# A change to a kernel

A Trainium2 kernel in raw Bass. Each change is traced through the code before it is run; then its result is given, and at the end why.

## The inputs

From the reference program:

~~~python
kernel_name = 'mk_flamingo_gated_d1_seqx_r4_9b02d5'
~~~

The reference program's inputs, by name, type and shape:

~~~text
x: float32 [1, 2048, 256]
ctx_1024: float32 [1, 1601, 256]
g_xattn: float32 [1]
g_ffn: float32 [1]
L0_xattn_ln_l_w: float32 [256]
L0_xattn_ln_l_b: float32 [256]
L0_xattn_ln_c_w: float32 [256]
L0_xattn_ln_c_b: float32 [256]
L0_xattn_Wq: float32 [256, 1024]
L0_xattn_Wkv: float32 [256, 2048]
L0_xattn_Wo: float32 [1024, 256]
L0_xattn_bo: float32 [256]
L0_ffn_w_gate: float32 [768, 256]
L0_ffn_w_up: float32 [768, 256]
L0_ffn_w_down: float32 [256, 768]
~~~

## The kernel

This version passes the check below. Parts that the changes do not touch are left out, as marked.

~~~python
from contextlib import ExitStack
import concourse.bass as bass
from concourse import mybir
ALU = mybir.AluOpType
ACT = mybir.ActivationFunctionType
AX_X = mybir.AxisListType.X
F32 = mybir.dt.float32
F32R = mybir.dt.float32r
I16 = mybir.dt.int16
I32 = mybir.dt.int32
U16T = mybir.dt.uint16
P = 128
N, S, DM = 2048, 1601, 256
H, DH = 16, 64
FF = 768
QB = 32
KT = DM // P
PAIRS = H // 2
NB = 512
NBS = N // NB
NT = N // P
ST = -(-S // P)
SLAST = S - (ST - 1) * P
SB = -(-S // NB)
LN3 = ST + NT
SEGS = PAIRS * NBS
WQ0, WT0 = SEGS // 2 - 2, SEGS - NBS
E_BUFS = 6
EPS = 1e-5
CLIP = 11.0
EXP_LO, EXP_HI = 1.6701700790245659e-05, 59874.14171519782
MAGIC = 12582912.0
QMAX = 32767.0
ROOT_MAGIC = 1597463007.0
NEWTON = 3
WMAX = 7.0
U16 = 65536.0
FT = FF // P
WBLK = FF // QB
FC = 2 * NB
FCH = FT * N // FC
def rows_of(st):
    return P if st < ST - 1 else SLAST
def cols_of(b):
    return min(NB, S - b * NB)
class Seg:
    def __init__(self, t0):
        self.t0 = t0
    def count(self, per_segment, c):
        return per_segment * self.t0 + c
    def next(self):
        return Seg(self.t0 + 1)
def segment_jobs(t):
    if t == 0:
        return [(2, ("lT", 1, 0)), (2, ("lT", 1, 1)), (4, ("q", 1)), (5, ("lT", 2, 0)), (6, ("lT", 2, 1)),
                (7, ("k", 1, 0)), (9, ("lT", 3, 0)), (10, ("lT", 3, 1)), (11, ("v", 1, 0))]
    p = t // NBS + 1
    wm = t - WT0
    if t == SEGS - 1:
        return [(2, ("den", t - 1)), (7, ("y", t - 1, 0)), (7, ("y", t - 1, 1))]
    if p < PAIRS:
        jobs = [(0, ("k", p, t % NBS)), (0, ("v", p, t % NBS)), (0, ("q", t + 1))]
        if t >= 2:
            jobs += [(6, ("y", t - 2, 0)), (6, ("y", t - 2, 1))]
        return jobs + [(6, ("den", t - 1))]
    jobs = [(0, ("wT", wm, 0)), (0, ("wT", wm, 1)), (4, ("q", t + 1)), (4, ("den", t - 1)), (6, ("wT", wm, 2))]
    if t == WT0:
        jobs += [(6, ("y", t - 2, 0)), (6, ("y", t - 2, 1))]
    return jobs + [(10, ("y", t - 1, 0)), (10, ("y", t - 1, 1))]
def job_table():
    order = [("cT", b, k) for b in range(SB) for k in range(KT)]
    order += [("lT", 0, k) for k in range(KT)] + [("q", 0)]
    order += [("k", 0, b) for b in range(SB)] + [("v", 0, b) for b in range(SB)]
    for t in range(SEGS):
        order += [key for _, key in segment_jobs(t)]
    order += [("den", SEGS - 1), ("y", SEGS - 1, 0), ("y", SEGS - 1, 1)]
    return {key: n for n, key in enumerate(order)}
JOBS = job_table()
def bank_of(key):
    return JOBS[key] % 2
def place_of(key, seg):
    return JOBS[key] // 2
def attention_ffn(nc, x, ctx_rows, g_xattn, g_ffn, ln_l_w, ln_l_b, ln_c_w, ln_c_b,
                  Wq, Wkv, Wo, bo, w_gate, w_up, w_down, out):
    inv_rows = nc.dram_tensor("inv_rows", (2, NB), F32).ap()
    with ExitStack() as ctx:
        def sb(name, shape, dt=F32, stack=ctx):
            return stack.enter_context(nc.sbuf_tensor(name, shape, dt))
        def sem(name):
            return ctx.enter_context(nc.semaphore(name))
        xacc = sb("xacc", [P, NT, DM])
        z = sb("z", [P, NT, DM])
        ident = sb("ident", [P, P])
        ones = sb("ones", [P, P])
        gates = sb("gates", [P, 2])
        tg = sb("tg", [P, 2])
        cols = sb("cols", [P, 4, KT])
        bo_t = sb("bo_t", [P, DM])
        stats = sb("stats", [P, LN3 + NT, 6])
        mv = sb("mv", [P, LN3 + NT, 2])
        lnt = sb("lnt", [P, 4, LN3 + NT])
        fst = sb("fst", [P, 5, 32])
        wdT = sb("wdT", [P, 2, FT, DM], F32R)
        with ExitStack() as early:
            ctxT = sb("ctxT", [P, KT, S], stack=early)
        wgu = sb("wgu", [P, 2, 2, KT, FF], F32R)
        with ExitStack() as att:
            latT = sb("latT", [P, KT, N], stack=att)
            vb = sb("vb", [P, 2, ST, P], stack=att)
            qb = sb("qb", [P, 2, NB], stack=att)
            kb = [sb(name, [P, ST * P], stack=att) for name in ("kb_even", "kb_odd")]
            e_buf = sb("e_buf", [P, E_BUFS, 2, NB], stack=att)
            acc = sb("acc", [P, 2, 2, NB], stack=att)
            rden = sb("rden", [P, NB], stack=att)
            den_row = sb("den_row", [P, NB], stack=att)
            den_spread = sb("den_spread", [P, NB // DH], stack=att)
            inv_spread = sb("inv_spread", [P, NB // DH], stack=att)
            oT = sb("oT", [P, 2, NB], stack=att)
            wst = sb("wst", [P, 2, 3, KT, P], stack=att)
            wo_raw = sb("wo_raw", [P, 2, DM], stack=att)
            wo_g = sb("wo_g", [P, 2, DM], stack=att)
            wdown1 = sb("wdown1", [P, FF], stack=att)
            wsc = sb("wsc", [P, 6, 3, WBLK], stack=att)
            e_flat = e_buf[:, :, :, :].rearrange("p a b n -> p (a b n)")
            crow = e_flat[:, 0:ST * DM].rearrange("p (t d) -> p t d", d=DM)
        with ExitStack() as ffn:
            fsc = sb("fsc", [P, 5, 4], stack=ffn)
            frow = sb("frow", [1, 5, 4], stack=ffn)
            pre = sb("pre", [1, 5], stack=ffn)
            gt = sb("gt", [P, FT, N], stack=ffn)
            with ExitStack() as first:
                hT = sb("hT", [P, 2, KT, N], F32R, stack=first)
                up = sb("up", [P, FT, N], stack=first)
            ui = sb("ui", [P, FT, N], I16, stack=ffn)
            sb("pad2", [P, (2 * KT * N - FT * N // 2)], stack=ffn)
            ohl = sb("ohl", [P, 2, 2, FT, DM], F32R, stack=ffn)
            oi = sb("oi", [P, 2, FT, DM], I16, stack=ffn)
        zf = z[:, :, :].rearrange("p t d -> p (t d)")
        hi16 = zf[:, 0:N].bitcast(I16)
        sg = zf[:, 0:2 * FC].rearrange("p (a f n) -> p a f n", a=2, f=2)
        gi = zf[:, 2 * FC:3 * FC].bitcast(I16).rearrange("p (a f n) -> p a f n", a=2, f=2)
        su = zf[:, 3 * FC:4 * FC].bitcast(U16T).rearrange("p (a f n) -> p a f n", a=2, f=2)
        wpiece = [zf[:, FF * n:FF * n + FF] for n in range(5)] + [wdown1[:, :]]
        psum = nc.psum_tensor("ps", [P, 8, NB], F32)
        ps = ctx.enter_context(psum)
        ps_s, ps_o, ps_m = ps[:, 0:4, :], ps[:, 4:6, :], ps[:, 6:8, :]
        sc = ps_s.rearrange("p (a h) n -> p a h n", h=2)
        in_ctx, in_x = [sem(f"in_ctx{b}") for b in range(SB)], [sem(f"in_x{b}") for b in range(NBS)]
        in_small, in_w = sem("in_small"), sem("in_w")
        w_loaded = [sem("w_loaded0"), sem("w_loaded1")]
        ident_zero, ident_done = sem("ident_zero"), sem("ident_done")
        dve_chain = sem("dve_chain")
        ctx_norm, lat_norm, lat_root, lat_pool = sem("ctx_norm"), sem("lat_norm"), sem("lat_root"), sem("lat_pool")
        w_inverse, w_scaled, w_round, w_quant = sem("w_inverse"), sem("w_scaled"), sem("w_round"), sem("w_quant")
        tanh_done, wo_scaled, bias_added, bias_scaled = sem("tanh_done"), sem("wo_scaled"), sem("bias_added"), sem("bias_scaled")
        padded = sem("padded")
        job_ready = [sem("job_ready0"), sem("job_ready1")]
        job_taken = [sem("job_taken0"), sem("job_taken1")]
        w_high = sem("w_high")
        scores_ready, exp_done, clip_done, pv_done = sem("scores_ready"), sem("exp_done"), sem("clip_done"), sem("pv_done")
# ... lines 161 to 173 left out
        def await_job(eng, key, seg=None):
            eng.wait_ge(job_ready[bank_of(key)], place_of(key, seg) + 1)
        def await_taken(eng, key, seg=None):
            eng.wait_ge(job_taken[bank_of(key)], place_of(key, seg) + 1)
        def await_all_taken(eng, keys, seg=None):
            for bank in range(2):
                mine = [key for key in keys if bank_of(key) == bank]
                if mine:
                    await_taken(eng, max(mine, key=JOBS.get), seg)
        def segments(eng, run):
            for t in range(SEGS):
                run(Seg(t))
        def chunk(a, e):
            f, b = 2 * (e // NBS), e % NBS
            return a[:, f:f + 2, b * NB:(b + 1) * NB]
        def h_piece(j):
            return hi16[:, j * NB:(j + 1) * NB]
        def f1_place(c):
            m, c = divmod(c, FT * NBS)
            return m, c // (2 * NBS) * 2 + c % 2, c // 2 % NBS
        def w_at(m, part, j):
            if m == 2:
                return wdT[:, part, :, :].rearrange("p f d -> p (f d)")[:, j * NB:(j + 1) * NB]
            return wgu[:, m, part, :, :].rearrange("p k f -> p (k f)")[:, j * NB:(j + 1) * NB]
        def await_ui(eng, e):
            eng.wait_ge((ui_pool, ui_done)[e % 2], e // 2 + 1)
        @block.sync
        def _(sp):
# ... lines 202 to 205 left out
            def load_x(b):
                sp.dma_start(xacc[:, 4 * b:4 * b + 4, :],
                             x[0, b * NB:(b + 1) * NB, :].rearrange("(t p) d -> p t d", p=P)).then_inc(in_x[b], 16)
# ... lines 209 to 214 left out
            def load_pair(p, parity):
                for n, (w, at) in enumerate(((Wq, 0), (Wkv, 0), (Wkv, H * DH))):
                    sp.dma_start(wst[:, parity, n, :, :],
                                 w[:, bass.ds(P * p + at, P)].rearrange("(k q) n -> q k n", q=P)).then_inc(w_loaded[parity], 16)
                sp.dma_start(wo_raw[:, parity, :], Wo[bass.ds(P * p, P), :]).then_inc(w_loaded[parity], 16)
# ... lines 220 to 223 left out
            def load_ffn_weights():
                await_taken(sp, ("lT", NBS - 1, 1))
                for n, w in enumerate((w_gate, w_up)):
                    sp.dma_start(zf[:, n * FT * DM:(n + 1) * FT * DM].rearrange("p (t d) -> p t d", d=DM),
                                 w.rearrange("(t p) d -> p t d", p=P)).then_inc(in_w, 16)
                for n in range(KT):
                    sp.dma_start(wpiece[4 + n], w_down[P * n:P * n + P, :]).then_inc(in_w, 16)
            def turn_denominator(t):
                await_taken(sp, ("den", t))
                if t:
                    sp.wait_ge(inv_done, t)
# ... lines 235 to 243 left out
            def run(seg):
                if seg.t0 == NBS:
                    load_ffn_weights()
                if seg.t0 % NBS == NBS - 1 and (seg.t0 + 5) // NBS < PAIRS:
                    p = (seg.t0 + 5) // NBS
                    await_taken(sp, ("q", seg.t0), seg)
                    sp.wait_ge(wo_scaled, p - 1)
                    load_pair(p, p % 2)
                if 1 <= seg.t0 < WT0:
                    turn_denominator(seg.t0 - 1)
            segments(sp, run)
# ... lines 255 to 276 left out
            def run(seg):
                t0 = seg.t0
                if t0 % NBS == 0:
                    p = t0 // NBS
                    pool.wait_ge(w_loaded[p % 2], (p // 2 + 1) * 64)
                    if t0 > NBS:
                        await_job(pool, ("y", t0 - NBS - 1, 1), seg)
                    pool.tensor_tensor(wo_g[:, p % 2, :], wo_raw[:, p % 2, :], tg[:, 0:1].to_broadcast([P, DM]),
                                       ALU.mult).then_inc(wo_scaled, 1)
            segments(pool, run)
            for e in range(FCH):
                pool.wait_ge(sig_done, e + 1)
                if e >= 2:
                    pool.wait_ge(gs_done, e - 1)
                pool.tensor_scalar(su[:, e % 2, :, :], sg[:, e % 2, :, :], U16, 1.0, ALU.mult, ALU.mult).then_inc(su_done, 1)
            pool.wait_ge(scale_done, 3)
            for e in range(0, FCH, 2):
                pool.tensor_scalar(chunk(ui, e), chunk(up, e), fsc[:, 2, 2:3], 1.0, ALU.mult, ALU.mult).then_inc(ui_pool, 1)
        @block.scalar
        def _(act):
            act.wait_ge(in_small, 16 * 7)
            nc.scalar.activation(tg[:, :], gates[:, :], ACT.Tanh).then_inc(tanh_done, 1)
            def take_T(key, dst, n, w):
                k = key[2]
                await_job(act, key)
                nc.scalar.activation(dst[:, k, key[1] * NB:key[1] * NB + w], ps_m[:, bank_of(key), 0:w], ACT.Identity,
                                     bias=cols[:, n + 1, k:k + 1], scale=cols[:, n, k:k + 1]).then_inc(job_taken[bank_of(key)], 1)
            def q_take(seg, t):
                key = ("q", t)
                await_job(act, key, seg)
                nc.scalar.copy(qb[:, t % 2, :], ps_m[:, bank_of(key), :]).then_inc(job_taken[bank_of(key)], 1)
            def k_take(seg, p, b):
                key, w = ("k", p, b), cols_of(b)
                await_job(act, key, seg)
                nc.scalar.copy(kb[p % 2][:, b * NB:b * NB + w], ps_m[:, bank_of(key), 0:w]).then_inc(job_taken[bank_of(key)], 1)
            def v_take(seg, p, b):
                key = ("v", p, b)
                await_job(act, key, seg)
                if b < SB - 1:
                    nc.scalar.copy(vb[:, p % 2, 4 * b:4 * b + 4, :],
                                   ps_m[:, bank_of(key), :].rearrange("p (t n) -> p t n", n=P)).then_inc(job_taken[bank_of(key)], 1)
                else:
                    if p < 2:
                        act.wait_ge(padded, 3)
                    nc.scalar.copy(vb[0:SLAST, p % 2, ST - 1, :], ps_m[0:SLAST, bank_of(key), 0:P]).then_inc(job_taken[bank_of(key)], 1)
            for b in range(SB):
                for k in range(KT):
                    take_T(("cT", b, k), ctxT, 2, cols_of(b))
            for k in range(KT):
                take_T(("lT", 0, k), latT, 0, NB)
            q_take(None, 0)
            for b in range(SB):
                k_take(None, 0, b)
            for b in range(SB):
                v_take(None, 0, b)
            def w_take(m, j):
                key = ("wT", m, j)
                await_job(act, key)
                nc.scalar.copy(w_at(m, 0, j), ps_m[:, bank_of(key), :]).then_inc(w_high, 1)
            def den_take(seg, t):
                key = ("den", t)
                await_job(act, key, seg)
                if t:
                    act.wait_ge(den_landed, 32 * t)
                nc.scalar.copy(den_row[:, :], ps_m[:, bank_of(key), :]).then_inc(job_taken[bank_of(key)], 1)
            def half_out(seg, t):
                act.wait_ge(pv_done, Seg(t).count(ST, ST))
                if t >= 2:
                    await_job(act, ("y", t - 2, 1), seg)
                nc.scalar.copy(oT[:, t % 2, :], ps_o[:, 0, :]).then_inc(o_half, 1)
            def run(seg):
                t0 = seg.t0
                for st in range(ST):
                    g = ST * t0 + st
                    act.wait_ge(scores_ready, seg.count(ST, st + 1))
                    if g >= E_BUFS:
                        act.wait_ge(pv_done, seg.count(ST, st + 1 - E_BUFS))
                        back = Seg(t0 if st >= E_BUFS else t0 - 1)
                        s0 = max((st - E_BUFS) % ST, 1)
                        act.wait_ge(summed, back.count(ST - 1, s0))
                    nc.scalar.activation(e_buf[:, g % E_BUFS, :, :], sc[:, g % 2, :, :], ACT.Exp,
                                         scale=float(DH) ** -0.5).then_inc(exp_done, 1)
                    p = t0 // NBS + 1
                    if st == 1 and t0 >= 1:
                        half_out(seg, t0 - 1)
                    if t0 == 0:
                        for b, k in {3: [(1, 0)], 4: [(1, 1)], 7: [(2, 0)], 8: [(2, 1)], 11: [(3, 0)], 12: [(3, 1)]}.get(st, []):
                            take_T(("lT", b, k), latT, 0, NB)
                        if st == 5:
                            q_take(seg, 1)
                        if st == 8:
                            k_take(seg, 1, 0)
                        if st == 12:
                            v_take(seg, 1, 0)
                        continue
                    if st == 2 and p < PAIRS:
                        k_take(seg, p, t0 % NBS)
                        v_take(seg, p, t0 % NBS)
                    if st == (2 if p < PAIRS else 6) and t0 + 1 < SEGS:
                        q_take(seg, t0 + 1)
                    if st == 8 and t0 < WT0:
                        den_take(seg, t0 - 1)
                    if WT0 <= t0 < WT0 + 3:
                        for j in {2: (0, 1), 8: (2,)}.get(st, ()):
                            w_take(t0 - WT0, j)
            segments(act, run)
            half_out(Seg(SEGS), SEGS - 1)
            act.wait_ge(scale_done, 1)
            for j in range(KT * NBS):
                k, b = j % KT, j // KT
                if k == 0:
                    act.wait_ge(hT_ready, max(j, 6) + 1)
                    nc.scalar.activation(h_piece(j), ps[:, j, :], ACT.Copy, scale=fsc[:, 0, 2:3]).then_inc(h_int_a, 1)
                act.wait_ge((h_int_a, h_int_v)[k], b + 1)
                nc.scalar.copy(hT[:, 0, k, b * NB:(b + 1) * NB], h_piece(j)).then_inc(h_high, 1)
            half = FT * NBS
            def f1_take(c):
                m, f, b = f1_place(c)
                act.wait_ge(f1_ready, c + 1)
                nc.scalar.copy((gt, up)[m][:, f, b * NB:(b + 1) * NB], ps[:, c % 7, :]).then_inc(f1_out, 1)
            for c in range(half):
                f1_take(c)
            for e in range(FCH):
                f1_take(half + 2 * e)
                f1_take(half + 2 * e + 1)
                if e == 0:
                    act.wait_ge(scale_done, 2)
                    act.wait_ge(h_low, KT * NBS)
                if e >= 2:
                    act.wait_ge(su_done, e - 1)
                    act.wait_ge(gs_done, e - 1)
                nc.scalar.activation(gi[:, e % 2, :, :], chunk(gt, e), ACT.Copy, scale=fsc[:, 1, 2:3]).then_inc(gi_done, 1)
                act.wait_ge(gi_done, e + 1)
                nc.scalar.activation(sg[:, e % 2, :, :], gi[:, e % 2, :, :], ACT.Sigmoid, scale=fsc[:, 1, 1:2]).then_inc(sig_done, 1)
            act.wait_ge(scale_done, 3)
            for e in range(FCH):
                if e >= 2:
                    act.wait_ge(o_done, e - 1)
                nc.scalar.activation(gi[:, e % 2, :, :], chunk(gt, e), ACT.Copy, scale=fsc[:, 3, 2:3]).then_inc(gq_done, 1)
                if e % 2:
                    nc.scalar.activation(chunk(ui, e), chunk(up, e), ACT.Copy, scale=fsc[:, 2, 2:3]).then_inc(ui_done, 1)
            for g in range(NT // 2):
                act.wait_ge(oi_done, g + 1)
                if g >= 2:
                    act.wait_ge(f2_ready, g - 1)
                nc.scalar.copy(ohl[:, g % 2, 0, :, :], oi[:, g % 2, :, :]).then_inc(o_high, 1)
        @block.vector
        def _(dve):
            chain = [0]
            def link(ins):
                chain[0] += 1
                ins.then_inc(dve_chain, 1)
                dve.wait_ge(dve_chain, chain[0])
            def moments(at, src, ready=None):
                for n, a in enumerate(src):
                    if ready and n in ready:
                        dve.wait_ge(ready[n], 16)
                    ins = dve.bn_stats(stats[0:a.shape[0], at + n, :], a)
                link(ins)
                for n, a in enumerate(src):
                    ins = dve.bn_aggr(mv[0:a.shape[0], at + n, :], stats[0:a.shape[0], at + n, :])
                link(ins)
            def inverse_root(*spans):
                for first, end, c1, c0 in spans:
                    ins = dve.tensor_scalar(lnt[:, 0, first:end], mv[:, first:end, 1], c1, c0, ALU.mult, ALU.add)
                link(ins)
                a, y, u = (lnt[:, j, spans[0][0]:spans[-1][1]] for j in range(3))
                link(dve.tensor_scalar(y.bitcast(I32), a.bitcast(I32), 1, None, ALU.logical_shift_right))
                link(dve.tensor_scalar(y.bitcast(I32), y.bitcast(I32), -1.0, ROOT_MAGIC, ALU.mult, ALU.add))
                for _ in range(NEWTON):
                    link(dve.tensor_tensor(u, y, y, ALU.mult))
                    link(dve.scalar_tensor_tensor(out=u, in0=u, scalar=-0.5, in1=a, op0=ALU.mult, op1=ALU.mult))
                    link(dve.scalar_tensor_tensor(out=y, in0=u, scalar=1.5, in1=y, op0=ALU.add, op1=ALU.mult))
            def normalise(at, src, dst, done):
                for n, (a, b) in enumerate(zip(src, dst)):
                    r = a.shape[0]
                    dve.tensor_scalar(b, a, mv[0:r, at + n, 0:1], lnt[0:r, 1, at + n:at + n + 1],
                                      ALU.subtract, ALU.mult).then_inc(done, 1)
            def top(dst, src):
                return dve.tensor_reduce(dst, src, AX_X, ALU.max, apply_absolute_value=True)
            def ffn_norm(b, piece):
                at = LN3 + 4 * b
                rows = [xacc[:, t, :] for t in range(4 * b, 4 * b + 4)]
                if piece == 0:
                    moments(at, rows)
                elif piece == 1:
                    inverse_root((at, at + 4, 1.0, EPS))
                elif piece == 2:
                    normalise(at, rows, [z[:, t, :] for t in range(4 * b, 4 * b + 4)], h_norm)
                else:
                    dve.wait_ge(h_norm, 4 * b + 4)
                    top(fst[:, 0, 2 * b:2 * b + 2], z[:, 4 * b:4 * b + 4, :].rearrange("p (a t) d -> p a (t d)", a=2)).then_inc(h_top, 1)
            link(dve.memset(ones[:, :], 1.0))
            for b in kb:
                dve.memset(b[:, S:ST * P], 0.0).then_inc(padded, 1)
            dve.memset(vb[DH:P, :, ST - 1, :], 0.0).then_inc(padded, 1)
            link(dve.memset(mv[:, ST - 1, :], 1.0))
            crows = [crow[0:rows_of(t), t, :] for t in range(ST)]
            lrows = [xacc[:, t, :] for t in range(NT)]
            waits = {4 * b: in_ctx[b] for b in range(SB)}
            waits[ST] = in_x[0]
            moments(0, crows + lrows[0:4], waits)
            twice = (1.0 + EPS, EPS * EPS)
            inverse_root((0, ST, 1.0, EPS), (ST, ST + 4, *twice))
            normalise(0, crows[0:4], crows[0:4], ctx_norm)
            normalise(4, crows[4:], crows[4:], ctx_norm)
            normalise(ST, lrows[0:4], [z[:, t, :] for t in range(4)], lat_norm)
            moments(ST + 4, lrows[4:], {4 * b: in_x[b + 1] for b in range(NBS - 1)})
            inverse_root((ST + 4, LN3, *twice))
            dve.scalar_tensor_tensor(out=lnt[:, 3, ST + 4:LN3], in0=mv[:, ST + 4:LN3, 0], scalar=-1.0,
                                     in1=lnt[:, 1, ST + 4:LN3], op0=ALU.mult, op1=ALU.mult).then_inc(lat_root, 1)
            def w_scales(w):
                blocks = wpiece[w].rearrange("p (n e) -> p n e", e=QB)
                dve.wait_ge(in_w, 64)
                link(top(wsc[:, w, 0, :], blocks))
                link(dve.tensor_scalar(wsc[:, w, 1, :], wsc[:, w, 0, :], 1.0 / WMAX, 1e-12, ALU.mult, ALU.max))
                dve.reciprocal(wsc[:, w, 2, :], wsc[:, w, 1, :]).then_inc(w_inverse, 1)
            def w_integers(w):
                dve.wait_ge(w_scaled, w + 1)
                dve.tensor_scalar(wpiece[w], wpiece[w], MAGIC, MAGIC, ALU.add, ALU.subtract).then_inc(w_round, 1)
            def w_low(m, j):
                key = ("wT", m, j)
                dve.wait_ge(w_high, 3 * m + j + 1)
                dve.tensor_tensor(w_at(m, 1, j), ps_m[:, bank_of(key), :], w_at(m, 0, j).bitcast(F32),
                                  ALU.subtract).then_inc(job_taken[bank_of(key)], 1)
            def w_multiply(w, row, ready, done):
                blocks = wpiece[w].rearrange("p (n e) -> p n e", e=QB)
                dve.wait_ge(ready, w + 1)
                dve.tensor_tensor(blocks, blocks, wsc[:, w, row, :].unsqueeze(2).to_broadcast([P, WBLK, QB]),
                                  ALU.mult).then_inc(done, 1)
            def add_e(seg, st):
                t0, r = seg.t0, rows_of(st)
                if st == 1:
                    a = e_buf[:, (ST * t0) % E_BUFS, :, :]
                else:
                    a = acc[0:r, t0 % 2, :, :]
                    dve.wait_ge(summed, seg.count(ST - 1, st - 1))
                dve.wait_ge(clip_done, seg.count(ST, st + 1))
                dve.tensor_tensor(acc[0:r, t0 % 2, :, :], a, e_buf[0:r, (ST * t0 + st) % E_BUFS, :, :],
                                  ALU.add).then_inc(summed, 1)
            def add_bias(b):
                dve.wait_ge(bias_scaled, 1)
                dve.wait_ge(lat_pool, NT - 4)
                rows = xacc[:, 4 * b:4 * b + 4, :]
                dve.tensor_tensor(rows, rows, bo_t[:, :].unsqueeze(1).to_broadcast([P, 4, DM]), ALU.add).then_inc(bias_added, 1)
            def invert(seg, t, c):
                bank, w = bank_of(("den", t)), NB // 4
                await_job(dve, ("den", t), seg)
                ins = dve.reciprocal(rden[:, c * w:(c + 1) * w], ps_m[:, bank, c * w:(c + 1) * w])
                if c == 3:
                    ins.then_inc(job_taken[bank], 1)
            def invert_spread(t):
                dve.wait_ge(den_landed, 32 * (t + 1))
                dve.reciprocal(inv_spread[:, :], den_spread[:, :]).then_inc(inv_done, 1)
            def scale_out(seg, t):
                if t < WT0 - 1:
                    dve.wait_ge(inv_landed, 32 * (t + 1))
                else:
                    await_taken(dve, ("den", t), seg)
                dve.wait_ge(o_out, Seg(t).count(1, 1))
                dve.tensor_tensor(oT[:, t % 2, :], oT[:, t % 2, :], rden[:, :], ALU.mult).then_inc(norm_done, 1)
            def join_out(seg, t):
                s = Seg(t)
                dve.wait_ge(o_half, s.count(1, 1))
                dve.tensor_tensor(oT[:, t % 2, :], ps_o[:, 1, :], oT[:, t % 2, :], ALU.add).then_inc(o_out, 1)
            def add_y(seg, t, half):
                key = ("y", t, half)
                n0 = 4 * (t % NBS) + 2 * half
                await_job(dve, key, seg)
                if t < NBS:
                    dve.wait_ge(bias_added, NBS)
                dst = xacc[:, n0:n0 + 2, :]
                dve.tensor_tensor(dst, ps_m[:, bank_of(key), :].rearrange("p (t d) -> p t d", d=DM), dst,
                                  ALU.add).then_inc(job_taken[bank_of(key)], 1)
            def run(seg):
                t0 = seg.t0
                p = t0 // NBS + 1
                for st in range(ST):
                    dve.wait_ge(exp_done, seg.count(ST, st + 1))
                    tile = e_buf[:, (ST * t0 + st) % E_BUFS, :, :]
                    dve.tensor_scalar(tile, tile, EXP_LO, EXP_HI, ALU.max, ALU.min).then_inc(clip_done, 1)
                    if st >= 2:
                        add_e(seg, st - 1)
                    elif st == 0 and t0 >= 1:
                        add_e(Seg(t0 - 1), ST - 1)
                    elif t0 >= 1:
                        join_out(seg, t0 - 1)
                    if t0 == 0 and 4 <= st < 4 + NBS:
                        add_bias(st - 4)
                    last = t0 == SEGS - 1
                    if WT0 <= t0 < WT0 + 3:
                        for j in {3: (0, 1), 8: (2,)}.get(st, ()):
                            w_low(t0 - WT0, j)
                    if st == 8 and 2 <= t0 <= WT0:
                        add_y(seg, t0 - 2, 0)
                        add_y(seg, t0 - 2, 1)
                    if st == 3 and 2 <= t0 <= WT0:
                        scale_out(seg, t0 - 2)
                    if st == 11 and 1 <= t0 < WT0:
                        invert_spread(t0 - 1)
                    for c in ((), range(4))[t0 >= WT0]:
                        if st == (4 if last else 6) + c // 2:
                            invert(seg, t0 - 1, c)
                    if st == (6 if last else 8) and t0 >= WT0:
                        scale_out(seg, t0 - 1)
                    if WQ0 <= t0 < WQ0 + 12 and (t0 - WQ0) % 2 == 0:
                        w = (t0 - WQ0) // 2
                        if st == 3:
                            w_scales(w)
                        if st == 4:
                            w_multiply(w, 2, w_inverse, w_scaled)
                        if st == 5:
                            w_integers(w)
                        if st == 6:
                            w_multiply(w, 1, w_round, w_quant)
                    if st == (9 if last else 12) and t0 >= WT0:
                        add_y(seg, t0 - 1, 0)
                        add_y(seg, t0 - 1, 1)
                    for first, b in {SEGS - 2: [(0, 0)], SEGS - 1: [(4, 1), (9, 2)]}.get(t0, []):
                        if st == first:
                            for half in range(2):
                                await_taken(dve, ("y", SEGS - NBS + b, half))
                        if first <= st < first + 4:
                            ffn_norm(b, st - first)
            segments(dve, run)
            end = Seg(SEGS)
            t = SEGS - 1
            add_e(Seg(t), ST - 1)
            join_out(end, t)
            den_bank, w = bank_of(("den", t)), NB // 2
            await_job(dve, ("den", t))
            dve.wait_ge(o_out, SEGS)
            for half in range(2):
                part = slice(w * half, w * half + w)
                ins = dve.reciprocal(rden[:, part], ps_m[:, den_bank, part])
                if half == 0:
                    link(ins)
                else:
                    ins.then_inc(job_taken[den_bank], 1)
                    await_taken(dve, ("den", t))
                dve.tensor_tensor(oT[:, t % 2, part], oT[:, t % 2, part], rden[:, part], ALU.mult).then_inc(last_norm, 1)
            for half in range(2):
                add_y(end, t, half)
                await_taken(dve, ("y", t, half))
                n = NT - 4 + 2 * half
                moments(LN3 + n, [xacc[:, n, :], xacc[:, n + 1, :]])
            for piece in (1, 2, 3):
                ffn_norm(NBS - 1, piece)
            def scale_of(n, w, pieces, turn):
                top(fsc[:, n:n + w, 0], fst[:, n:n + w, 0:pieces]).then_inc(col_ready, 1)
                dve.wait_ge(colT_ready, turn + 1)
                real, row = pre[:, n:n + w], [frow[:, n:n + w, j] for j in range(4)]
                link(top(row[0], ps[0:1, 7, 0:P * w].rearrange("p (w q) -> p w q", q=P)))
                link(dve.scalar_tensor_tensor(out=row[1], in0=row[0], scalar=1.0 / QMAX, in1=real, op0=ALU.mult, op1=ALU.mult))
                link(dve.tensor_scalar(row[2], row[1], 1e-12, None, ALU.max))
                link(dve.reciprocal(row[3], row[2]))
                dve.tensor_tensor(row[3], row[3], real, ALU.mult).then_inc(max_ready, 1)
                dve.wait_ge(bc_ready, turn + 1)
                dve.tensor_copy(fsc[:, n:n + w, 1:3], ps[:, 7, 0:2 * w].rearrange("p (w q) -> p w q", q=2)).then_inc(scale_done, 1)
                dve.wait_ge(scale_done, turn + 1)
            dve.memset(pre[:, :], 1.0).then_inc(h_top, 1)
            dve.wait_ge(h_top, NBS + 1)
            scale_of(0, 1, 2 * NBS, 0)
            link(dve.tensor_scalar(pre[:, 1:3], pre[:, 1:3], frow[:, 0, 2:3], None, ALU.mult))
            def h_integers(j):
                dve.wait_ge(hT_ready, max(j, 6) + 1)
                dve.tensor_scalar(h_piece(j), ps[:, j, :], fsc[:, 0, 2:3], None, ALU.mult).then_inc(h_int_v, 1)
            h_integers(1)
            for j in range(KT * NBS):
                k, b = j % KT, j // KT
                if k == 0 and b + 1 < NBS:
                    h_integers(j + 3)
                dve.wait_ge(h_high, j + 1)
                dve.tensor_tensor(hT[:, 1, k, b * NB:(b + 1) * NB], h_piece(j),
                                  hT[:, 0, k, b * NB:(b + 1) * NB].bitcast(F32), ALU.subtract).then_inc(h_low, 1)
            pieces = FT * NBS
            def f1_top(m, e):
                dve.wait_ge(f1_out, pieces * m + 2 * e + 2)
                return top(fst[:, 1 + m, 2 * e:2 * e + 2], chunk((gt, up)[m], e))
            for e in range(FCH):
                ins = f1_top(0, e)
            link(ins)
            scale_of(1, 1, pieces, 1)
            link(dve.tensor_scalar(pre[:, 3:4], frow[:, 1, 2:3], 1.0 / U16, None, ALU.mult))
            for e in range(FCH):
                up_top = f1_top(1, e)
                if e == FCH - 1:
                    link(up_top)
                dve.wait_ge(su_done, e + 1)
                dve.tensor_tensor(chunk(gt, e), gi[:, e % 2, :, :], su[:, e % 2, :, :], ALU.mult).then_inc(gs_done, 1)
                if e >= 1:
                    dve.wait_ge(gs_done, e)
                    top(fst[:, 3, 2 * e - 2:2 * e], chunk(gt, e - 1))
            dve.wait_ge(gs_done, FCH)
            link(top(fst[:, 3, pieces - 2:pieces], chunk(gt, FCH - 1)))
            scale_of(2, 2, pieces, 2)
            link(dve.tensor_tensor(pre[:, 4:5], frow[:, 3, 2:3], frow[:, 2, 2:3], ALU.mult))
            for e in range(FCH):
                dve.wait_ge(gq_done, e + 1)
                await_ui(dve, e)
                dve.tensor_tensor(chunk(gt, e), gi[:, e % 2, :, :], chunk(ui, e), ALU.mult).then_inc(o_done, 1)
                if e >= 1:
                    dve.wait_ge(o_done, e)
                    top(fst[:, 4, 2 * e - 2:2 * e], chunk(gt, e - 1))
            dve.wait_ge(o_done, FCH)
            link(top(fst[:, 4, pieces - 2:pieces], chunk(gt, FCH - 1)))
            scale_of(4, 1, pieces, 3)
            link(dve.tensor_tensor(fsc[:, 4, 3:4], fsc[:, 4, 1:2], tg[:, 1:2], ALU.mult))
            def out_integers(g):
                if g >= 2:
                    dve.wait_ge(o_high, g - 1)
                    dve.wait_ge(o_low, g - 1)
                dve.tensor_scalar(oi[:, g % 2, :, :], gt[:, :, DM * g:DM * g + DM], fsc[:, 4, 2:3], None,
                                  ALU.mult).then_inc(oi_done, 1)
            def out_low(g):
                dve.wait_ge(o_high, g + 1)
                dve.wait_ge(oi_done, g + 1)
                dve.tensor_tensor(ohl[:, g % 2, 1, :, :], oi[:, g % 2, :, :], ohl[:, g % 2, 0, :, :].bitcast(F32),
                                  ALU.subtract).then_inc(o_low, 1)
            def result(g):
                dve.wait_ge(f2_ready, g + 1)
                dve.scalar_tensor_tensor(out=z[:, 2 * g:2 * g + 2, :], in0=ps[:, g % 4, :].rearrange("p (t d) -> p t d", d=DM),
                                         scalar=fsc[:, 4, 3:4], in1=xacc[:, 2 * g:2 * g + 2, :],
                                         op0=ALU.mult, op1=ALU.add).then_inc(f2_out, 1)
# ... lines 701 to 710 left out
        def _(pe):
            def bank_free(key, seg=None):
                n = place_of(key, seg)
                if JOBS[key] >= 2:
                    pe.wait_ge(job_taken[bank_of(key)], n)
                return ps_m[:, bank_of(key), :]
            def transposes(key, tiles):
                bank = bank_free(key)
                for i, (r, src) in enumerate(tiles):
                    ins = pe.transpose(bank[:, P * i:P * i + r], src, ident[0:r, 0:r])
                ins.then_inc(job_ready[bank_of(key)], 1)
            def q_job(seg, t, at):
                bank = bank_free(("q", t), seg)
                pe.wait_ge(w_loaded[at[0]], at[1])
                b = t % NBS
                if t < NBS:
                    await_all_taken(pe, [("lT", b, k) for k in range(KT)])
                for k in range(KT):
                    ins = pe.matmul(bank, wst[:, at[0], 0, k, :], latT[:, k, b * NB:(b + 1) * NB], start=(k == 0), stop=(k == KT - 1))
                ins.then_inc(job_ready[bank_of(("q", t))], 1)
            def k_job(seg, p, b, at):
                key, w = ("k", p, b), cols_of(b)
                bank = bank_free(key, seg)
                pe.wait_ge(w_loaded[at[0]], at[1])
                for k in range(KT):
                    ins = pe.matmul(bank[:, 0:w], wst[:, at[0], 1, k, :], ctxT[:, k, b * NB:b * NB + w], start=(k == 0), stop=(k == KT - 1))
                ins.then_inc(job_ready[bank_of(key)], 1)
            def v_job(seg, p, b, at):
                key = ("v", p, b)
                bank = bank_free(key, seg)
                for i, st in enumerate(range(4 * b, min(4 * b + 4, ST))):
                    r = rows_of(st)
                    for k in range(KT):
                        ins = pe.matmul(bank[0:r, P * i:P * i + P], ctxT[:, k, P * st:P * st + r], wst[:, at[0], 2, k, :],
                                        start=(k == 0), stop=(k == KT - 1))
                ins.then_inc(job_ready[bank_of(key)], 1)
            def den_job(seg, t):
                bank = bank_free(("den", t), seg)
                s = Seg(t)
                pe.wait_ge(summed, s.count(ST - 1, ST - 1))
                for h in range(2):
                    ins = pe.matmul(bank[DH * h:DH * h + DH, :], ones[:, 0:DH], acc[:, t % 2, h, :], start=True, stop=True)
                ins.then_inc(job_ready[bank_of(("den", t))], 1)
            def y_job(seg, t, half):
                key = ("y", t, half)
                bank = bank_free(key, seg)
                s = Seg(t)
                if t == SEGS - 1:
                    pe.wait_ge(last_norm, half + 1)
                else:
                    pe.wait_ge(norm_done, s.count(1, 1))
                p = t // NBS
# ... lines 763 to 767 left out
            def loaded(p, seg):
                v = 64 * (p // 2 + 1)
                return p % 2, v
            def scores(seg, st):
                t0 = seg.t0
                g, p = ST * t0 + st, t0 // NBS
                if t0 == 0 and st == ST - 1:
                    pe.wait_ge(padded, 3)
                if st == 0:
                    keys = [("k", p, b) for b in range(SB)] if t0 % NBS == 0 and t0 else []
                    await_all_taken(pe, keys + [("q", t0)], seg)
                if t0 == 0 and st % 4 == 0:
                    await_taken(pe, ("k", 0, st // 4))
                if g >= 2:
# ... lines 782 to 788 left out
            def values(seg, st):
                t0 = seg.t0
                g, p = ST * t0 + st, t0 // NBS
                if st % 4 == 0 and t0 % NBS == 0:
                    await_taken(pe, ("v", p, st // 4), seg)
                if st == 0 and t0 >= 1:
                    pe.wait_ge(o_out, seg.count(1, 0))
                pe.wait_ge(clip_done, seg.count(ST, st + 1))
# ... lines 797 to 808 left out
            def lat_transpose(b, k):
                if b == 0:
                    pe.wait_ge(lat_norm, 4)
                else:
                    pe.wait_ge(lat_pool, 4 * b)
                transposes(("lT", b, k), [(P, z[:, 4 * b + i, P * k:P * k + P]) for i in range(4)])
# ... lines 815 to 825 left out
            def w_transposes(key):
                _, m, j = key
                pe.wait_ge(w_quant, 2 * m + 2)
                tiles = []
                for n in range(4 * j, 4 * j + 4):
                    if m < 2:
                        k, f = n // FT, n % FT
                        at = DM * (FT * m + f) + P * k
                        tiles.append((P, zf[:, at:at + P]))
                    else:
                        f, d = n // KT, n % KT
                        tiles.append((P, wpiece[4 + d][:, P * f:P * f + P]))
                transposes(key, tiles)
            def run(seg):
                t0 = seg.t0
                for st in range(ST):
# ... lines 842 to 845 left out
                    for key in [k for at, k in segment_jobs(t0) if at == st]:
                        kind = key[0]
                        if kind == "den":
                            den_job(seg, t0 - 1)
                        elif kind == "q":
# ... lines 851 to 857 left out
                        elif kind == "lT":
                            lat_transpose(key[1], key[2])
                        else:
                            w_transposes(key)
                    values(seg, st)
# ... lines 863 to 867 left out
            def spread_max(n, w, turn):
                if turn:
                    pe.wait_ge(scale_done, turn)
                pe.wait_ge(col_ready, turn + 1)
                for j in range(w):
                    ins = pe.transpose(ps[0:1, 7, P * j:P * j + P], fsc[:, n + j, 0:1], ident[:, :])
                ins.then_inc(colT_ready, 1)
            def spread_scale(n, w, turn):
                pe.wait_ge(max_ready, turn + 1)
                pe.matmul(ps[:, 7, 0:2 * w], ones[0:1, :], frow[:, n:n + w, 2:4], start=True, stop=True).then_inc(bc_ready, 1)
            def split(out_ap, lhs, rhs, first, last):
                for n, (i, j) in enumerate(((0, 0), (0, 1), (1, 0))):
                    ins = pe.matmul(out_ap, lhs(i), rhs(j), start=(first and n == 0), stop=(last and n == 2))
                return ins
            await_taken(pe, ("y", SEGS - 1, 0))
            await_taken(pe, ("y", SEGS - 1, 1))
# ... lines 884 to 895 left out
            for c in range(2 * half):
                m, f, b = f1_place(c)
                if c < 2 * NBS and c % 2 == 0:
                    pe.wait_ge(h_low, KT * b + KT)
                if c < 7:
                    pe.wait_ge((h_int_a, h_int_v)[c % 2], c // 2 + 1)
                else:
                    pe.wait_ge(f1_out, c - 6)
                for k in range(KT):
# ... lines 905 to 923 left out
_INS = ['x', 'ctx_1024', 'g_xattn', 'g_ffn', 'L0_xattn_ln_l_w', 'L0_xattn_ln_l_b', 'L0_xattn_ln_c_w', 'L0_xattn_ln_c_b',
        'L0_xattn_Wq', 'L0_xattn_Wkv', 'L0_xattn_Wo', 'L0_xattn_bo', 'L0_ffn_w_gate', 'L0_ffn_w_up', 'L0_ffn_w_down']
def kernel(**inputs):
# ... lines 927 to 932 left out
    for name in _INS:
        a = _np.ascontiguousarray(inputs[name])
        arrays[f"in_{name}_dram"] = a
        args.append(nc.dram_tensor(f"in_{name}_dram", a.shape, _mybir.dt.from_np(a.dtype), kind="ExternalInput").ap())
    args.append(nc.dram_tensor("out_0_dram", (1, N, DM), F32, kind="ExternalOutput").ap())
    attention_ffn(nc, *args)
    r = _run(nc, [arrays], core_ids=[0])
    return r.results[0]["out_0_dram"]
~~~

## The check

Each version is built for the chip and then run in the instruction-level simulator with its race detector on. The run must end, and the outputs must be finite and agree with the reference within bounds. A version can fail by a data race, a semaphore race, a deadlock, NaN or inf, wrong values, a read of memory that it has not written, or a refusal by the build. The simulator fills memory that was never written with NaN and refuses most reads of bytes that still belong to an earlier tile. The race detector takes semaphore waits and drains, with what follows from them, as order. Queue order serves between TensorE's matmuls and transposes, except in the row-tile case below; on another engine it does not order a compute instruction's write after an earlier compute instruction's read, whatever the distance. It also counts as data races, when nothing orders them, two engines on one PSUM bank and 32-partition quadrant, reads included; two matmuls from different row tiles of one tiling mode into one bank and quadrant; and two Pool instructions in which different Q7 cores both read or both write the same 16 partitions, the cores being counted from each operand's start partition. A wait on an engine's compute instruction covers its earlier compute instructions. Most reads of SBUF or PSUM bytes last written under another tensor's name are refused, padding included.

## Change 1, to the kernel above

~~~diff
--- before.py
+++ after.py
@@ -61,8 +61,8 @@
     if p < PAIRS:
         jobs = [(0, ("k", p, t % NBS)), (0, ("v", p, t % NBS)), (0, ("q", t + 1))]
         if t >= 2:
-            jobs += [(6, ("y", t - 2, 0)), (6, ("y", t - 2, 1))]
-        return jobs + [(6, ("den", t - 1))]
+            jobs += [(0, ("y", t - 2, 0)), (0, ("y", t - 2, 1))]
+        return jobs + [(0, ("den", t - 1))]
     jobs = [(0, ("wT", wm, 0)), (0, ("wT", wm, 1)), (4, ("q", t + 1)), (4, ("den", t - 1)), (6, ("wT", wm, 2))]
     if t == WT0:
         jobs += [(6, ("y", t - 2, 0)), (6, ("y", t - 2, 1))]
@@ -374,7 +374,7 @@
                         v_take(seg, p, t0 % NBS)
                     if st == (2 if p < PAIRS else 6) and t0 + 1 < SEGS:
                         q_take(seg, t0 + 1)
-                    if st == 8 and t0 < WT0:
+                    if st == 2 and t0 < WT0:
                         den_take(seg, t0 - 1)
                     if WT0 <= t0 < WT0 + 3:
                         for j in {2: (0, 1), 8: (2,)}.get(st, ()):
@@ -552,6 +552,11 @@
                 t0 = seg.t0
                 p = t0 // NBS + 1
                 for st in range(ST):
+                    if st == 8 and t0 == WT0:
+                        w_low(0, 2)
+                    if st == 8 and t0 == WT0:
+                        add_y(seg, t0 - 2, 0)
+                        add_y(seg, t0 - 2, 1)
                     dve.wait_ge(exp_done, seg.count(ST, st + 1))
                     tile = e_buf[:, (ST * t0 + st) % E_BUFS, :, :]
                     dve.tensor_scalar(tile, tile, EXP_LO, EXP_HI, ALU.max, ALU.min).then_inc(clip_done, 1)
@@ -565,30 +570,27 @@
                         add_bias(st - 4)
                     last = t0 == SEGS - 1
                     if WT0 <= t0 < WT0 + 3:
-                        for j in {3: (0, 1), 8: (2,)}.get(st, ()):
+                        for j in {3: (0, 1), 8: (2,) if t0 > WT0 else ()}.get(st, ()):
                             w_low(t0 - WT0, j)
-                    if st == 8 and 2 <= t0 <= WT0:
-                        add_y(seg, t0 - 2, 0)
-                        add_y(seg, t0 - 2, 1)
-                    if st == 3 and 2 <= t0 <= WT0:
-                        scale_out(seg, t0 - 2)
-                    if st == 11 and 1 <= t0 < WT0:
+                    if st == 6 and 1 <= t0 < WT0:
                         invert_spread(t0 - 1)
+                    if st == 12 and 1 <= t0 < WT0:
+                        scale_out(seg, t0 - 1)
                     for c in ((), range(4))[t0 >= WT0]:
                         if st == (4 if last else 6) + c // 2:
                             invert(seg, t0 - 1, c)
                     if st == (6 if last else 8) and t0 >= WT0:
                         scale_out(seg, t0 - 1)
-                    if WQ0 <= t0 < WQ0 + 12 and (t0 - WQ0) % 2 == 0:
+                    if st == 2 and WQ0 <= t0 < WQ0 + 12 and (t0 - WQ0) % 2 == 0:
                         w = (t0 - WQ0) // 2
-                        if st == 3:
-                            w_scales(w)
-                        if st == 4:
-                            w_multiply(w, 2, w_inverse, w_scaled)
-                        if st == 5:
-                            w_integers(w)
-                        if st == 6:
-                            w_multiply(w, 1, w_round, w_quant)
+                        w_scales(w)
+                        w_multiply(w, 2, w_inverse, w_scaled)
+                    if st == 2 and 2 <= t0 < WT0:
+                        add_y(seg, t0 - 2, 0)
+                        add_y(seg, t0 - 2, 1)
+                    if st == 2 and WQ0 <= t0 < WQ0 + 12 and (t0 - WQ0) % 2 == 0:
+                        w_integers(w)
+                        w_multiply(w, 1, w_round, w_quant)
                     if st == (9 if last else 12) and t0 >= WT0:
                         add_y(seg, t0 - 1, 0)
                         add_y(seg, t0 - 1, 1)
~~~

### Trace

1. The diff in order.
 - `segment_jobs`: for 1 <= t < 28, "y"(t-2) and "den"(t-1) move from step 6 to step 0 of the PE; `JOBS` order is affected only if the list order changes.
 - ACT `run`: `den_take` moves from st 8 to st 2 (t0 < 28), touching ps_m, `den_row`, `job_taken`, `den_landed`.
 - DVE `run`, top: for t0 == 28, `w_low(0, 2)` and the two `add_y(26)` go before the `exp_done` wait of st 8.
 - DVE: the old `w_low` entry excludes t0 = 28 at st 8; the old `add_y` at st 8 goes; `scale_out(t0-2)` at st 3 becomes `scale_out(t0-1)` at st 12 for t0 < 28; `invert_spread` goes from st 11 to st 6.
 - DVE: weight quantisation (t0 = 14, 16, ..., 24) is gathered at st 2, with `add_y(t0-2)` between its halves.

2. Job numbering. The list stays k, v, q, y0, y1, den for 2 <= t < 28, and k, v, q, den for t = 1. `job_table` follows list order, so banks and places are unchanged, and the PE still issues in that order. In one segment, with a the bank of k: k a, v b, q a, y0 b, y1 a, den b. Each `bank_free` waits for all earlier takings on its bank, so increments of one `job_taken` by ACT and DVE are serialised by the PE job between them. No semaphore race arises from mixing the two engines.

3. Can the PE stall for ever at step 0, a middle segment, t = 10? q needs k taken, which ACT does at st 2 after exp(2). That dependency existed before, with q already at step 0, so a version that ends must issue scores(2) before these jobs. Lines 842 to 845 of `run` are left out; that is an inference from the passing order. ACT then does `k_take`, `v_take`, `q_take` and blocks in `den_take(9)`. PE: y0 needs v taken, y1 needs q taken; both come before `den_take` on ACT. den needs y0 taken, by DVE.
 DVE reaches st 2 with exp_done 133 = 13*10+3, which ACT gave before its takes. `add_y(8, 0)` takes y0, PE runs den, ACT copies. The circle is open.

4. What does DVE need before that `add_y`? st 0: `add_e(Seg(9), 12)`, which makes summed 120, the value `den_job(9)` waits for. st 1: `join_out(9)` waits o_half 10; ACT's `half_out(9)` at st 1 waits pv_done 130 (PE values of segment 9, issued before segment 10's jobs) and y(7,1), issued in segment 9. st 2: `add_e(1)` needs clip_done. All are behind nothing the stalled PE still owes.

5. y at step 0 waits `norm_done` t-1, that is `scale_out(t-2)`. It now runs at st 12 of segment t-1, before DVE enters segment t. First: y(0) in segment 2 needs `scale_out(0)` at st 12 of segment 1. Last under the rule: y(25) in segment 27 needs `scale_out(25)` in segment 26. The value exists in time; lines 763 to 767 of `y_job` are left out and likely concern wo_g. For pairs 2 to 6, wo_g for pair p becomes available once y(4p-5) is ready, in segment 4p-3, well before y(4p) in segment 4p+2.

6. The denominator loop in segment t0: den(t0-1) is taken by ACT at st 2; SP `turn_denominator(t0-1)` waits that and `inv_done` t0-1 (`invert_spread(t0-2)`, st 6 of the segment before). den_landed reaches 32*t0, DVE `invert_spread(t0-1)` at st 6 raises inv_done to t0, and `scale_out(t0-1)` at st 12 waits inv_landed 32*t0. Lines 235 to 243 are left out; the printed waits form no circle. t0 = 1: den_take(0) has no landed wait, inv_done 1, inv_landed 32. t0 = 27: t = 26 is below WT0-1, SP's last turn is 26, inv_landed 864.

7. Overwrites in that loop. Does `rden` get rewritten while a scaling reads it? The DMA for t follows inv_done t+1, from `invert_spread(t)` at segment t+1 st 6; `scale_out(t-1)` stands earlier on DVE, at segment t st 12, and a wait on a later instruction covers it. `inv_spread`: `invert_spread(t)` follows `scale_out(t-1)`, which waited inv_landed 32*t, so the old reads have landed. `den_row`: ACT keeps `act.wait_ge(den_landed, 32 * t)`. `den_spread`: `sp.wait_ge(inv_done, t)` stays.

8. `acc` parity. `den_job(t-1)` reads acc[(t-1)%2]; DVE rewrites it at st 2 of segment t+1. The order came from DVE's den_landed wait, through `job_taken` and `job_ready`. That wait is now at st 6 of segment t, still ahead.

9. `oT` parity. `half_out(t)` writes in segment t+1 after y(t-2,1) is ready, issued in segment t. y(t-2) itself waited norm_done, so DVE's scaling write is ordered as well.

10. Segment 28. Jobs through step 6: wT0 a, wT1 b at 0; q a, den b at 4; wT2 a, y26_0 b, y26_1 a at 6. The moved `w_low(0, 2)` waits w_high 3, from ACT `w_take` at st 8 after exp(8). Does exp(8) need DVE's clip of st 8, now behind `w_low`? It waits scores_ready for step 8, pv_done up to step 2 and summed s0 = 2, all reached by DVE st 5. scores(8) must already precede the step 6 jobs, because y26_1 waited for a `w_low` that stood behind exp_done of step 8. So ACT proceeds. y26_0 needs den taken, by `invert` c = 3 at st 7; y26_1 needs wT2 taken by this `w_low`; both `add_y` follow. The old code also had this order, w_low, then add_y.

11. `scale_out(26)` is no longer in segment 28; is it lost? It runs at t0 = 27 st 12, and `scale_out(27)` stays at st 8 of 28, so norm_done gets each t once, in order. `invert` writes rden on DVE at st 6 of 28: queue order alone would not cover the earlier read, but `add_e` in segment 28 waits `summed` of an add issued after `scale_out(26)`, which covers it.

12. Quantisation at t0 = 14: `w_scales(0)` links twice and incs w_inverse; `w_multiply` waits w_inverse 1, w_integers waits w_scaled 1, the last multiply waits w_round 1. Interposed `add_y(12)` touches xacc and ps_m only. in_w 64 comes from loads issued at segment 4. w = 5 ends in segment 24; w_quant 6 is ready before segment 28.

13. xacc: `add_y(0)` in segment 2 waits bias_added 4, from segment 0. Repeated addition at t and t+4 has many `summed` waits between. No operand, shape or allocation changes.

14. Weighing: no fault is found. The riskiest move is three engines meeting at one step, with ACT blocked in `den_take`; the take order (q before den on ACT) and `add_y` at DVE st 2 close it. The residue is the unseen body of `turn_denominator` and the PE `run`. The forecast is that the run should end with the right values.

Verdict before the run: it passes the check (chance of passing: 85 in 100).

### Result

The version passed the check. It also gave the right result on a Trainium2 chip.

## Why change 1 passed

A near version deadlocked:

~~~text
DeadlockException: Deadlock detected!
simulate(): machine quiescent with 9 timeline(s) still parked — deadlock:
  Core 0: ACT waits for PE, PE waits for ACT.
  Core 0: ACT is stuck at I-2340 (EventSemaphore, just before kernel.py:357): scores_ready (Sem133) is 373 and must be >= 374. PE I-10634 (Matmult, kernel.py:786) would add 1, but comes 10 instructions after I-10622, where PE is stuck; 42 more instructions would add to it.
[cut]
~~~

From that version to this one:

~~~diff
--- before.py
+++ after.py
@@ -554,4 +554,6 @@
                 for st in range(ST):
                     if st == 8 and t0 == WT0:
+                        w_low(0, 2)
+                    if st == 8 and t0 == WT0:
                         add_y(seg, t0 - 2, 0)
                         add_y(seg, t0 - 2, 1)
@@ -569,5 +571,5 @@
                     last = t0 == SEGS - 1
                     if WT0 <= t0 < WT0 + 3:
-                        for j in {3: (0, 1), 8: (2,)}.get(st, ()):
+                        for j in {3: (0, 1), 8: (2,) if t0 > WT0 else ()}.get(st, ()):
                             w_low(t0 - WT0, j)
                     if st == 6 and 1 <= t0 < WT0:
~~~

The fragile place is segment 28, where change 1 moves `add_y(26)` ahead of `dve.wait_ge(exp_done, ...)` of step 8. PE's step 6 jobs run ("wT", 0, 2), ("y", 26, 0), ("y", 26, 1), on alternate banks. The first and third share a bank, so `pe.wait_ge(job_taken[bank_of(key)], n)` holds the third until `w_low(0, 2)` has taken the first. `add_y(seg, t0 - 2, 1)` waits for that third job, so `w_low(0, 2)` must precede it on DVE. The new line does that. It needs only `w_high` 3, from ACT's step 8, whose scores are issued before these jobs.

The near version left `w_low(0, 2)` after the step 8 clip, behind `add_y`. DVE then waits for a job that PE cannot issue. The message fits: `scores_ready` is 373 = 13*28 + 9, so scores 0 to 8 are done and ACT waits for 374, step 9. I-10622 is likely the `bank_free` wait of ("y", 26, 1). The message names ACT as PE's partner; DVE is read from the code, as the report is cut and ACT also increments `job_taken`.

The kernel before change 1 ran `w_low` and then `add_y` inside step 8. The deciding rule, one queue's order against the bank hand-off, comes from the code.

The trace in hindsight. The forecast was right. Step 10 decided it: it found that y26_1 needs wT2 taken, that `w_low` now stands before both `add_y`, and that scores(8) precede the step 6 jobs; the near run's 373 confirms the last.

Step 1 is false in "for 1 <= t < 28, "y"(t-2)": the y jobs need `t >= 2`; only "den" starts at 1. Step 14 ranked the three engines at one step as riskiest, while the near run broke at the order step 10 had closed.

Steps 3, 5 and 6 leaned on left-out lines of `run`, `y_job` and `turn_denominator`. The pass settles those for the simulator; the stated chip run gave the right result too.

To carry over. When a consumer is moved earlier on an engine that also frees a shared PSUM bank, list the jobs on that bank in issue order. Check that the engine's freeing of each earlier job still stands before its wait for the later one.
